# A change to a kernel

A Trainium2 kernel in Tile for eight cores. Each change is traced through the code before it is run; then its result is given, and at the end why.

## The inputs

From the reference program:

~~~python
kernel_name = 'mk_macaron_d1_jaxref_r2_a7ff87'
~~~

The reference program's inputs, by name, type and shape, before any split over the cores:

~~~text
L0_attn_x: bfloat16 [1, 4096, 1024]
L0_attn_W_in: bfloat16 [2048, 1024]
L0_attn_conv_w: bfloat16 [1024, 4]
L0_attn_conv_b: bfloat16 [1024]
L0_attn_W_xproj: bfloat16 [96, 1024]
L0_attn_W_dt: bfloat16 [1024, 64]
L0_attn_b_dt: bfloat16 [1024]
L0_attn_A_log: bfloat16 [1024, 16]
L0_attn_Dskip: bfloat16 [1024]
L0_attn_W_out: bfloat16 [1024, 1024]
L0_ffn_weight: bfloat16 [1024, 1024]
L0_ffn_bias: bfloat16 [1024]
~~~

## The kernel

This version passes the check below. Parts that the changes do not touch are left out, as marked.

~~~python
from contextlib import ExitStack
import concourse.bass as bass
import concourse.tile as tile
from concourse import mybir
from concourse.masks import make_identity
F32 = mybir.dt.float32
BF16 = mybir.dt.bfloat16
F16 = mybir.dt.float16
ALU = mybir.AluOpType
AF = mybir.ActivationFunctionType
AX = mybir.AxisListType
P = 128
D = 1024
KB = D // P
NST = 16
NCH = 4
CT = 1024
GROUP = [list(range(8))]
SEGS = ((0, 0, CT), (1, 0, CT), (2, 0, CT), (3, 0, 512), (3, 512, 512))
NSEG = len(SEGS)
LN_EPS = 1e-5
W_EPS = 1e-10
# ... lines 23 to 36 left out
def kernel(tc, ins, outs):
# ... lines 38 to 43 left out
    bc_d = [nc.dram_tensor(f"bc_scratch{c}", [96, CT], F16) for c in range(NCH)]
    with ExitStack() as es:
        const = es.enter_context(tc.tile_pool(name="const", bufs=1))
        work = es.enter_context(tc.tile_pool(name="work", bufs=2))
        stage = es.enter_context(tc.tile_pool(name="stage", bufs=4))
        scanp = es.enter_context(tc.tile_pool(name="scanp", bufs=3))
        bcp = es.enter_context(tc.tile_pool(name="bcp", bufs=4))
        psw = es.enter_context(tc.tile_pool(name="psw", bufs=2, space=bass.MemoryType.PSUM))
        psy = es.enter_context(tc.tile_pool(name="psy", bufs=1, space=bass.MemoryType.PSUM))
        es.enter_context(tc.manual_schedule())
        def bank(tag, shape=(P, 512), dtp=F32):
            return psw.tile(list(shape), dtp, name="ps_" + tag, tag=tag)
        free = {"PE": 0.0, "ACT": 0.0, "DVE": 0.0, "POOL": 0.0, "SP": 0.0, "DMA": 0.0, "X": 0.0}
        ev = {}
        land = {}
        agents = []
        state = {"lock": None, "table": None}
        chosen = {}
        HOP = 0.2
        class Op:
            def __init__(
                self, eng, dur=0.0, deps=(), sets=None, lat=0.0, table=None, lock=None, unlock=None, dma=0.0, pre=0.0,
                post=0.0,
            ):
                self.alts = [(eng, dur, 0.0)] if isinstance(eng, str) else eng
                self.deps, self.sets, self.lat, self.table = deps, sets, lat, table
                self.lock, self.unlock, self.dma, self.pre, self.post = lock, unlock, dma, pre, post
        def Load(dma, deps=(), sets=None):
            return Op("SP", 0.4, deps=deps, sets=sets, dma=dma, pre=0.95, post=0.95)
        class Agent:
            def __init__(self, gen, prio):
                self.gen, self.prio, self.last = gen, prio, 0.0
                self.req = next(gen)
            def best(self):
                r = self.req
                t = self.last if r.deps == () else 0.0
                for d in r.deps:
                    if d not in ev:
                        return None
                    t = max(t, ev[d])
                if r.lock is not None:
                    if state["lock"] is not None:
                        return None
                    t = max(t, land.get(r.lock, 0.0))
                out = None
                for eng, dur, pen in r.alts:
                    d = dur
                    if eng == "ACT" and r.table and r.table != state["table"]:
                        d += 1.3
                    start = max(t, free[eng])
                    key = start + d + pen
                    if out is None or key < out[0]:
                        out = (key, start, d, eng)
                return out
        def run():
            while agents:
                pick = None
                for a in agents:
                    b = a.best()
                    if b is None:
                        continue
                    k = (b[1], a.prio)
                    if pick is None or k < pick[0]:
                        pick = (k, a, b)
                assert pick is not None, [a.req.deps for a in agents]
                _, a, (_, start, d, eng) = pick
                r = a.req
                a.last = start + d + r.lat
                if eng != "X":
                    free[eng] = start + d
                    a.last += HOP
                if r.dma:
                    free["DMA"] = max(start + d + r.pre, free["DMA"]) + r.dma
                    a.last = free["DMA"] + r.post + HOP
                if r.sets:
                    ev[r.sets] = a.last
                if eng == "ACT" and r.table:
                    state["table"] = r.table
# ... lines 122 to 129 left out
                except StopIteration:
                    agents.remove(a)
        def collective(shared_outs, bodies, names, stream, dma, shared_ins=(), afters=None, gate=()):
            yield Op("POOL", 0.15, deps=gate, sets=names[0] + "sig", lock=stream, dma=0.02, pre=0.35, post=0.35)
            with tc.collective(
                replica_groups=GROUP, shared_outs=shared_outs, shared_ins=list(shared_ins), sems=len(bodies), stream=stream
            ) as cc:
                for i, (body, name) in enumerate(zip(bodies, names)):
                    deps = (names[0] + "sig",) + ((afters[i],) if afters else ())
                    yield Op(
                        "POOL", 0.12, deps=deps, sets=name, dma=dma[i] if isinstance(dma, tuple) else dma, pre=0.35, post=0.2,
                        unlock=stream if i == len(bodies) - 1 else None,
                    )
                    body(cc, cc.sems[i])
        def send_op(out, in_, **kw):
            def body(cc, sem):
                inc = cc.remote_dma_broadcast_einops(out, in_, remote_sem=sem, **kw)
                cc.wait_inc(sem, inc, acquire=[out])
            return body
        def a2a(out, in_, name, stream, after, gate, dma=0.75, pat="R P S F -> S P R F"):
            return collective([out], [send_op(out, in_, rearrange=pat)], [name], stream, dma, afters=[after], gate=gate)
        def allgather(outs_, ins_, names, stream, dma, afters=None, gate=()):
            return collective(
                outs_, [send_op(o, i, repeat="R P F -> S P R F") for o, i in zip(outs_, ins_)], names, stream, dma,
                afters=afters, gate=gate,
            )
        wfn = bcp.tile([P, KB, P], BF16, name="wfn", tag="cc")
        xt = [stage.tile([P, D], BF16, name="xt") for _ in range(NCH)]
        winn = bcp.tile([P, 2 * KB, P], BF16, name="winn", tag="bb")
        won = bcp.tile([P, KB, P], BF16, name="won", tag="cc")
# ... lines 160 to 163 left out
        def load_col(name, key, w=1):
            raw = const.tile([P, w], BF16, name=name + "_r")
            src = ins[key]
            if w == 1:
                src = src.unsqueeze(1)
            nc.sync.dma_start(raw[:], src)
            return raw, const.tile([P, w], F32, name=name)
        cols = {}
        for name, key, w in (
            ("cw", "L0_attn_conv_w", 4), ("cb", "L0_attn_conv_b", 1), ("bdt", "L0_attn_b_dt", 1),
            ("alog", "L0_attn_A_log", NST), ("dsk", "L0_attn_Dskip", 1),
        ):
            cols[name] = load_col(name, key, w)
        wxn = const.tile([96, P], BF16, name="wxn")
        nc.sync.dma_start(wxn[:], ins["L0_attn_W_xproj"])
        wdn = const.tile([P, 64], BF16, name="wdn")
        nc.sync.dma_start(wdn[:], ins["L0_attn_W_dt"])
        biasr = const.tile([P, D], BF16, name="biasr")
        nc.gpsimd.memset(biasr[:], 0.0)
        nc.sync.dma_start(biasr[0:1, :], ins["L0_ffn_bias"].unsqueeze(0))
        ident = const.tile([P, P], BF16, name="ident")
        make_identity(nc, ident[:])
        ones = const.tile([P, P], F32, name="ones")
        nc.vector.memset(ones[:], 0.5 / (D * D))
        mhalf = const.tile([P, 1], F32, name="mhalf")
        nc.vector.memset(mhalf[:], -0.5)
        ident16 = const.tile([P, P], F16, name="ident16")
        nc.vector.tensor_copy(ident16[:], ident[:])
        e0 = const.tile([P, P], BF16, name="e0")
        nc.vector.memset(e0[:], 0.0)
        nc.vector.memset(e0[0:1, :], 0.5)
        wxT = const.tile([P, 96], BF16, name="wxT")
        wdT = const.tile([96, P], BF16, name="wdT")
        nc.vector.memset(wdT[:], 0.0)
        amat = const.tile([P, NST], F32, name="amat")
        cdiag = const.tile([P, 4, P], BF16, name="cdiag")
        ddiag = const.tile([P, P], BF16, name="ddiag")
        cw, cb, bdt, alog, dsk = (cols[k][1] for k in ("cw", "cb", "bdt", "alog", "dsk"))
        wfT = const.tile([P, KB, D], BF16, name="wfT")
        winu = const.tile([P, KB, D], BF16, name="winu")
        winz = const.tile([P, KB, D], BF16, name="winz")
        woutT = const.tile([P, KB, D], BF16, name="woutT")
        acc = const.tile([P, 2], F32, name="acc")
        accs = const.tile([P, 8, 2], F32, name="accs")
        th = const.tile([P, 1], F32, name="th")
        nth = const.tile([P, 1], F32, name="nth")
        sh = const.tile([P, 1], F32, name="sh")
        wsh = {
            "f": work.tile([P, D], BF16, name="wshf", tag="x2", bufs=2),
            "u": work.tile([P, D], BF16, name="wshu", tag="xnTc", bufs=1),
            "z": work.tile([P, D], BF16, name="wshz", tag="yT", bufs=1),
            "o": work.tile([P, D], BF16, name="wsho", tag="yr", bufs=1),
        }
        def scale_chain():
            yield Op("DVE", 0.65, deps=("wfn",), sets="acc0")
            nc.vector.tensor_reduce(
                acc[:, 0:1], wfn[:, 0:4, :], axis=AX.XY, op=ALU.add, apply_absolute_value=True
            )
            yield Op("ACT", 0.6, deps=("wfn",), sets="acc1")
            junk = work.tile([P, 512], BF16, name="junk", tag="uT", bufs=1)
            nc.scalar.activation(
                junk[:], wfn[:, 4:8, :].rearrange("p b i -> p (b i)"), AF.Abs, accum_out=acc[:, 1:2]
            )
        def late_loads():
# ... lines 228 to 236 left out
            for c in range(2, NCH):
# ... lines 238 to 240 left out
                else:
                    for cs, lo, w in SEGS:
                        if cs == c:
# ... lines 244 to 246 left out
                            )
        def transposed(src, key, tag, sets, deps, nev=1):
            yield Op("PE", 0.9, deps=deps, sets=sets + "pt")
            pt = bank(tag, (P, KB, P), BF16)
            for j in range(KB):
                nc.tensor.transpose(pt[:, j, :], src[:, j, :], ident[:])
            w = KB // nev
            for h in range(nev):
                yield Op("ACT", 0.9 / nev + 0.05, deps=(sets + "pt",), sets=sets + (str(h) if nev > 1 else ""))
                nc.scalar.copy(
                    wsh[key][:, h * w * P : (h + 1) * w * P],
                    pt[:, h * w : (h + 1) * w, :].rearrange("p b i -> p (b i)"),
                )
        def ternarise():
# ... lines 261 to 271 left out
            tern = work.tile([P, KB, P], BF16, name="tern", tag="xnTa", bufs=1)
            tl = work.tile([P, KB, P], BF16, name="tl", tag="x1nT")
# ... lines 274 to 286 left out
        def small_consts():
# ... lines 288 to 291 left out
            nc.scalar.activation(amat[:], alog[:], AF.Exp)
            yield Op("DVE", 1.0)
            nc.vector.tensor_scalar_mul(amat[:], amat[:], -1.0)
            for k in range(4):
                nc.vector.tensor_scalar_mul(cdiag[:, k, :], ident[:], cw[:, k : k + 1])
            nc.vector.tensor_scalar_mul(ddiag[:], ident[:], dsk[:, 0:1])
            yield Op("PE", 0.3)
            pt = bank("pb", (P, P), BF16)
            nc.tensor.transpose(pt[:, :96], wxn[:], ident[:96, :96])
            pt2 = bank("pb", (P, P), BF16)
            nc.tensor.transpose(pt2[:64, :], wdn[:], ident[:])
            yield Op("ACT", 0.4, sets="consts")
            nc.scalar.copy(wxT[:], pt[:, :96])
            nc.scalar.copy(wdT[:64, :], pt2[:64, :])
        def stats_dve(halves, tag, key):
            st = work.tile([P, 2, 6], F32, name="st" + tag)
            for h in range(2):
                nc.vector.bn_stats(st[:, h, :], halves[h])
            mv = work.tile([P, 2], F32, name="mv" + tag)
            nc.vector.bn_aggr(mv[:], st[:])
            rs = work.tile([P, 1], F32, name="rs" + tag)
            nc.vector.tensor_scalar(rs[:], mv[:, 1:2], LN_EPS, None, ALU.add)
            return mv[:, 0:1], rs[:], 1.0
        def stats_sums(sq, tag, rows):
            sm = work.tile([P, 2], F32, name="sm" + tag)[:rows, :]
            nc.vector.tensor_tensor(sm, sq[:, 0:2], sq[:, 2:4], ALU.add)
            nsq = work.tile([P, 1], F32, name="nsq" + tag)[:rows, :]
            nc.vector.tensor_scalar(nsq, sm[:, 0:1], -1.0 / (D * D), sm[:, 0:1], ALU.mult, ALU.mult)
            rs = work.tile([P, 1], F32, name="rs" + tag)[:rows, :]
            nc.vector.scalar_tensor_tensor(rs, sm[:, 1:2], LN_EPS, nsq, ALU.add, ALU.add)
            return sm[:, 0:1], rs, 1.0 / D
        def normalise(halves, mean, rs, mdiv, scale_ap, name, dtp, tag, key, xn=None, rows=P):
            yield Op("POOL", 0.5, sets=key + "p")
            nc.gpsimd.tensor_tensor(rs, rs, mhalf[:rows, :], ALU.pow)
            yield Op("DVE", 0.5, deps=(key + "p",) + (("sh",) if scale_ap is not None else ()))
            if scale_ap is not None:
                nc.vector.tensor_scalar(rs, rs, scale_ap[:rows, :], None, ALU.mult)
            nm = work.tile([P, 1], F32, name="nm" + tag)[:rows, :]
            nc.vector.tensor_scalar(nm, mean, -mdiv, rs, ALU.mult, ALU.mult)
            if xn is None:
                xn = work.tile([P, D], dtp, name="xn" + tag, bufs=1)[:rows, :]
            yield Op([("ACT", 1.33, 0.0), ("DVE", 1.44 if dtp == F16 else 0.7, 1.0)])
            for h in range(2):
                dst = xn[:, h * 512 : h * 512 + 512]
                if chosen["eng"] == "ACT":
                    nc.scalar.activation(dst, halves[h], AF.Identity, bias=nm, scale=rs)
                else:
                    nc.vector.tensor_scalar(dst, halves[h], rs, nm, ALU.mult, ALU.add)
            yield Op("PE", 0.7)
            pt = bank(tag, (P, KB, P), dtp)
            idt = ident if dtp == BF16 else ident16
            for j in range(KB):
                nc.tensor.transpose(pt[:, j, :rows], xn[:, j * P : j * P + P], idt[:rows, :rows])
            yield Op("ACT", 0.9 if rows == P else 0.5, sets=key)
            xnT = work.tile([P, KB, P], dtp, name=name, bufs=2 if name == "x1nT" else 1)
            nc.scalar.copy(xnT[:, :, :rows], pt[:, :, :rows])
            return xnT
        def evac_norm(pss, evs, dst, name, scale_ap, dtp, src_psum, tag, key, ptag, rows=P):
            sq = work.tile([P, 4], F32, name="sq" + ptag)[:rows, :]
            xn = work.tile([P, D], dtp, name="xn" + ptag, bufs=1)[:rows, :]
            dst = dst[:rows, :]
            pss = [p[:rows, :] for p in pss]
            for h in range(2):
                sl = slice(h * 512, h * 512 + 512)
                yield Op("ACT", 0.5, deps=(evs[h],), sets=key + f"s{h}")
                nc.scalar.activation(dst[:, sl], pss[h], AF.Copy, accum_out=sq[:, 2 * h : 2 * h + 1])
                yield Op("ACT", 0.5, sets=key + f"q{h}")
                nc.scalar.activation(
                    xn[:, sl], pss[h], AF.Square, scale=1.0 / 32.0, accum_out=sq[:, 2 * h + 1 : 2 * h + 2]
                )
            yield Op("DVE", 0.6, deps=(key + "s1", key + "q1"))
            mean, rs, mdiv = stats_sums(sq, ptag, rows)
            halves = pss if src_psum else halves_of(dst)
            return (yield from normalise(halves, mean, rs, mdiv, scale_ap, name, dtp, ptag, key, xn, rows))
        def halves_of(t):
            return [t[:, 0:512], t[:, 512:1024]]
        def ffn_half(src, xnT, h, tag):
            sl = slice(h * 512, h * 512 + 512)
            ps = bank(tag)
            nc.tensor.matmul(ps[:], e0[:], biasr[:, sl], start=True, stop=False)
            nc.tensor.matmul(ps[:], ident[:], src[:, sl], start=False, stop=False)
            for k in range(KB):
                nc.tensor.matmul(ps[:], xnT[:, k, :], wfT[:, k, sl], start=False, stop=(k == KB - 1))
            return ps
        x1nTs, ubufs, zTs, ucs, dts, dtus, yps = {}, {}, {}, {}, {}, {}, {}
        def proj_half(w, x1nT, h, tag):
            ps = bank(tag, (P, 4, P))
            for j in range(4):
                ob = h * 4 + j
                for k in range(KB):
                    nc.tensor.matmul(
                        ps[:, j, :], w[:, k, ob * P : ob * P + P], x1nT[:, k, :], start=(k == 0), stop=(k == KB - 1)
                    )
            return ps
        ln1 = {}
        def ln1_stats():
            for c in range(NCH):
                yield Op("DVE", 1.65, deps=(f"xt{c}",), sets=f"ln1{c}")
                ln1[c] = stats_dve(halves_of(xt[c]), f"l{c}", None)
        def stage_a(c, gate=()):
            k = f"a{c}"
            x1 = xt[c]
            yield Op("X", 0.0, deps=gate + (f"ln1{c}",))
            mean, rs, mdiv = ln1[c]
            xnT = yield from normalise(halves_of(x1), mean, rs, mdiv, sh[:, 0:1], "xnTa", BF16, "pa", k + "xn")
            yield Op("PE", 2.9, deps=(k + "xn", "wfT0"), sets=k + "f0")
            pss = [ffn_half(x1, xnT, 0, "pa")]
            yield Op("PE", 2.9, deps=(k + "xn", "wfT1"), sets=k + "f1")
            pss.append(ffn_half(x1, xnT, 1, "pa"))
            x1nT = yield from evac_norm(
                pss, (k + "f0", k + "f1"), x1, "x1nT", None, F16, True, "x1nT", k + "x1n", "pa"
            )
            x1nTs[c] = x1nT
            uT = work.tile([P, KB, P], F16, name="uT", bufs=1)
            yield Op("PE", 2.6, deps=(k + "x1n", "winu"), sets=k + "u0")
            p0 = proj_half(winu, x1nT, 0, "pa")
            yield Op("PE", 2.6, deps=(k + "x1n",), sets=k + "u1")
            p1 = proj_half(winu, x1nT, 1, "pa")
            def evac():
                yield Op("ACT", 0.5, deps=(k + "u0",))
                nc.scalar.copy(uT[:, 0:4, :], p0[:])
                yield Op("ACT", 0.5, deps=(k + "u1",), sets=k + "u")
                nc.scalar.copy(uT[:, 4:8, :], p1[:])
            agents.append(Agent(evac(), 2))
            if c >= 2:
                yield Op("X", 0.0, deps=(k + "u1", f"b{c - 1}cv"))
            ub = work.tile([P, 16 + CT], F16, name="ub")
            ubufs[c] = ub
            segs = [s for s in SEGS if s[0] == c]
            if len(segs) == 1:
                yield from a2a(
                    ub[:, 16:].rearrange("p (r f) -> p r f", r=8), uT[:], k + "ub", "ub", k + "u", (k + "u1",)
                )
            else:
                outs_, bodies = [], []
                for _, lo, w in segs:
                    t = w // 8
                    o = ub[:, 16 + lo : 16 + lo + w].rearrange("p (r f) -> p r f", r=8)
                    outs_.append(o)
                    bodies.append(
                        send_op(o, uT[:, :, lo // 8 : lo // 8 + t], rearrange="R P S F -> S P R F")
                    )
                names = [k + f"ub_{i}" for i in range(len(segs) - 1)] + [k + "ub"]
                yield from collective(
                    outs_, bodies, names, "ub", 0.5, afters=[k + "u"] * len(segs), gate=(k + "u1",)
                )
        zps = {}
        def stage_z(c, fin, gate=()):
            k = f"z{c}"
            yield Op("PE", 2.6, deps=gate + ("winz",) + ((f"c{c - 2}yg",) if c >= 2 else ()), sets=k + "0")
            zps[c] = [proj_half(winz, x1nTs[c], 0, "pa")]
            yield Op("PE", 2.6, sets=k + "1")
            zps[c].append(proj_half(winz, x1nTs[c], 1, "pa"))
            if fin:
                yield Op("ACT", 1.14, table="silu", sets=k)
                silu_z(c)
        def silu_z(c):
            zT = stage.tile([P, KB, P], F16, name="zT", bufs=2)
            zTs[c] = zT
            for h in range(2):
                nc.scalar.activation(zT[:, h * 4 : h * 4 + 4, :], zps[c][h][:], AF.Silu)
        def stage_b(c, with_z=True, gate=()):
# ... lines 454 to 472 left out
            uc = work.tile([P, CT], F16, name="uc")
# ... lines 474 to 484 left out
            pr = work.tile([96, CT], F16, name="pr", bufs=1)
            def evac():
                yield Op("ACT", 1.0, deps=(k + "px",), sets=k + "pr")
                for h in range(2):
                    nc.scalar.copy(pr[:, h * 512 : h * 512 + 512], pxs[h][:96, :])
            agents.append(Agent(evac(), 0))
            shd = work.tile([12, CT], F16, name="shd", bufs=1)
            def rs_body(cc, sem):
                inc = cc.remote_dma_broadcast_einops(
                    shd[:], pr[:], remote_sem=sem, reduce="R (S p) f -> S p f", op=ALU.add
                )
                cc.wait_inc(sem, inc, acquire=[shd[:]], acquire_for_writing=[pr[:]])
            xd = work.tile([96, CT], F16, name="xd", bufs=1)
            bcd = bc_d[c][:, :]
# ... lines 499 to 507 left out
            for h in range(2):
                ps = bank("pb")
                nc.tensor.matmul(ps[:], wdT[:], xd[:, h * 512 : h * 512 + 512], start=True, stop=True)
                pds.append(ps)
            yield Op(
                "ACT", 1.14, table="softplus", deps=(k + "pd",) + ((f"da{(c - 1) * NST - 1}",) if c >= 2 else ()),
                sets=k + "dt",
            )
            dt = work.tile([P, CT], F32, name="dt")
            dts[c] = dt
            for h in range(2):
                nc.scalar.activation(dt[:, h * 512 : h * 512 + 512], pds[h][:], AF.Softplus, bias=bdt[:, 0:1])
            yield Op(
                "DVE", 1.14, deps=(k + "dt",) + ((f"b_{(c - 1) * NST - 1}",) if c >= 2 else ()), sets=k + "dtu"
            )
            dtu = work.tile([P, CT], BF16, name="dtu")
            nc.vector.tensor_tensor(dtu[:], uc[:], dt[:], ALU.mult)
            dtus[c] = dtu
        def stage_c(g):
            c, lo, w_seg = SEGS[g]
            k = f"c{g}"
            T, t0 = w_seg // 8, lo // 8
            yT = work.tile([P, CT], BF16, name="yT", tag="yT", bufs=1)
            def evac():
                yield Op("ACT", w_seg / 1024.0, deps=(f"y{g * NST + NST - 1}",), sets=k + "y")
                for o in range(0, w_seg, 512):
                    nc.scalar.copy(yT[:, o : o + 512], yps[g][:, lo + o : lo + o + 512])
            yield Op("X", 0.0, deps=(f"s{g * NST + NST - 1}",) + ((f"c{g - 1}yg",) if g else ()))
            agents.append(Agent(evac(), 1))
            yr = work.tile([P, 8, P], BF16, name="yr", tag="yr", bufs=1)[:, :, :T]
# ... lines 538 to 543 left out
            nc.vector.tensor_tensor(yr, yr, zTs[c][:, :, t0 : t0 + T], ALU.mult)
            pss = []
            for h in range(2):
                sl = slice(h * 512, h * 512 + 512)
                yield Op(
                    "PE", 2.7, deps=(k + "yg", "woutT") + ((f"c{g - 2}g3",) if g >= 2 else ())
                    + ((f"c{g - 1}e3",) if g else ()), sets=k + f"o{h}",
                )
                ps = bank("pc")
                nc.tensor.matmul(ps[:T, :], ident[:, t0 : t0 + T], xt[c][:, sl], start=True, stop=False)
                for kk in range(KB):
                    nc.tensor.matmul(ps[:T, :], yr[:, kk, :], woutT[:, kk, sl], start=False, stop=(kk == KB - 1))
                pss.append(ps)
            x2 = work.tile([P, D], BF16, name="x2", tag="x2", bufs=2)[:T, :]
            xnT = yield from evac_norm(
                pss, (k + "o0", k + "o1"), x2, "xnTc", sh[:, 0:1], BF16, False, "xnTc", k + "xn", "pc", T
            )
            last = g == NSEG - 1
            np_ = 4
            w = D // np_
            def ffn_part(i):
                sl = slice(i * w, i * w + w)
                ps = bank("pc")[:T, :w]
                nc.tensor.matmul(ps, e0[:, :T], biasr[:, sl], start=True, stop=False)
                nc.tensor.matmul(ps, ident[:T, :T], x2[:, sl], start=False, stop=False)
                for kk in range(KB):
                    nc.tensor.matmul(ps, xnT[:, kk, :T], wfT[:, kk, sl], start=False, stop=(kk == KB - 1))
                return ps
            def chain():
                pf = {}
                for i in range(np_):
                    yield Op(
                        "PE", 5.8 / np_, deps=(k + "xn",) + ((k + f"e{i - 2}",) if i >= 2 else ()), sets=k + f"f{i}"
                    )
                    pf[i] = ffn_part(i)
                    if i >= 1:
                        yield Op("ACT", 1.0 / np_ + 0.1, deps=(k + f"f{i - 1}",), sets=k + f"e{i - 1}")
                        nc.scalar.copy(x2[:, (i - 1) * w : i * w], pf[i - 1])
                yield Op("ACT", 1.0 / np_ + 0.1, deps=(k + f"f{np_ - 1}",), sets=k + f"e{np_ - 1}")
                nc.scalar.copy(x2[:, D - w : D], pf[np_ - 1])
            def store(i, og):
                base = c * CT + lo
                nc.sync.dma_start(
                    out_d[base : base + w_seg, i * w : i * w + w].rearrange("(r p) f -> p r f", p=T), og
                )
            if last:
                ogs = [
                    bcp.tile([P, 8, w], BF16, name="ogl", tag="bb" if i % 2 else "cc")[:T, :, :] for i in range(np_)
# ... lines 592 to 598 left out
                def stores():
                    for i in range(np_):
                        yield Load(1.6 * T / P, deps=(names[i],))
                        store(i, ogs[i])
                agents.append(Agent(stores(), 1))
                yield from ag
            else:
                def outputs():
                    for i in range(0, np_, 2):
                        prev = f"c{g}st{i - 1}" if i else (f"c{g - 1}st{np_ - 1}" if g else None)
                        yield Op("X", 0.0, deps=(k + f"e{i + 1}",) + ((prev,) if prev else ()))
                        ogs = [work.tile([P, 8, w], BF16, name="og", bufs=2)[:T, :, :] for _ in range(2)]
                        yield from allgather(
                            ogs, [x2[:, j * w : j * w + w] for j in (i, i + 1)],
                            [k + f"g{i}", k + f"g{i + 1}"], "og", 1.5 * T / P, afters=[k + f"e{i}", k + f"e{i + 1}"],
                            gate=(k + f"e{i + 1}",),
                        )
                        for j in range(2):
                            yield Load(1.6 * T / P, deps=(k + f"g{i + j}",), sets=k + f"st{i + j}")
                            store(i + j, ogs[j])
                agents.append(Agent(chain(), 1))
                agents.append(Agent(outputs(), 1))
        bbs, ccs, das, bs, hcs, hhs, hstate = {}, {}, {}, {}, {}, {}, {}
        NG = NSEG * NST
        NDA, NB, NHH, NHC = 4, 4, 3, 3
        def unit(g):
            c, lo, w = SEGS[g // NST]
            return c, g % NST, slice(lo, lo + w), w
        groups, group_of = [], {}
        for sg, (_, _, w_) in enumerate(SEGS):
            per = 2 * CT // w_
            for n_ in range(0, NST, per):
                for m_ in range(per):
                    group_of[sg * NST + n_ + m_] = (len(groups), m_)
                groups.append((sg, n_, per))
        def loads_agent():
            for q, (sg, n, per) in enumerate(groups):
                c, lo, w = SEGS[sg]
                deps = (f"b{c}ag",)
                old = groups[q - 4] if q >= 4 else None
                last_use = old[0] * NST + old[1] + old[2] - 1 if old else None
                ahead = (f"s{sg * NST + n - 5}",) if q >= 3 else ()
                for rows, name, tag, use, store in ((64, "bb", "bb", "b_", bbs), (80, "cc", "cc", "hc", ccs)):
                    yield Load(1.6, deps=deps + ahead + ((f"{use}{last_use}",) if old else ()), sets=f"{name}{q}")
                    t = bcp.tile([P, 2 * CT], F16, name=name, tag=tag)[:].rearrange("p (m w) -> p m w", w=w)
                    nc.sync.dma_start(t, bc_d[c][rows + n : rows + n + per, lo : lo + w].partition_broadcast(P))
                    store[q] = t
        def da_agent():
            for g in range(NG):
                c, n, sl, w = unit(g)
                yield Op(
                    "ACT", 0.2 + 0.84 * w / CT, deps=(f"b{c}dt",) + ((f"s{g - NDA}",) if g >= NDA else ()),
                    table="exp", sets=f"da{g}",
                )
                da = scanp.tile([P, CT], F32, name="da", bufs=NDA)[:, :w]
                nc.scalar.activation(da, dts[c][:, sl], AF.Exp, scale=amat[:, n : n + 1])
                das[g] = da
        def b_agent():
            for g in range(NG):
                c, n, sl, w = unit(g)
                q, m = group_of[g]
                yield Op(
                    [("POOL", 0.05 + 2.08 * w / CT, 0.0), ("DVE", 0.07 + 0.53 * w / CT, 2.0 * w / CT)],
                    deps=(f"b{c}dtu", f"bb{q}") + ((f"s{g - NB}",) if g >= NB else ()), sets=f"b_{g}",
                )
                eng = nc.gpsimd if chosen["eng"] == "POOL" else nc.vector
                b = scanp.tile([P, CT], BF16, name="b", bufs=NB)[:, :w]
                eng.tensor_tensor(b, dtus[c][:, sl], bbs[q][:, m, :], ALU.mult)
                bs[g] = b
        def s_agent():
            for g in range(NG):
                c, n, sl, w = unit(g)
                sg = g // NST
                yield Op(
                    "DVE", 0.13 + 2.13 * w / CT, deps=(f"da{g}", f"b_{g}")
                    + ((f"hc{g - NHH}",) if g >= NHH else ())
                    + ((f"hs{min(g - NHH, NG - NST - 1)}",) if g >= NHH else ())
                    + ((f"hs{g - NST}",) if g >= NST else ()),
                    sets=f"s{g}",
                )
                if n == 0 and sg < NSEG - 1:
                    hstate[sg] = work.tile([P, NST], F32, name="hs")
                hh = scanp.tile([P, CT], BF16, name="hh", bufs=NHH)[:, :w]
                init = 0.0 if sg == 0 else hstate[sg - 1][:, n : n + 1]
                nc.vector.tensor_tensor_scan(hh, das.pop(g), bs.pop(g), init, ALU.mult, ALU.add)
                hcs[g] = hh
                hhs[g] = hh
        def hs_agent():
            for g in range(NG - NST):
                c, n, sl, w = unit(g)
                yield Op("ACT", 0.15, deps=(f"s{g}",), sets=f"hs{g}")
                nc.scalar.copy(hstate[g // NST][:, n : n + 1], hhs.pop(g)[:, w - 1 : w])
        def hc_agent():
            for g in range(NG):
                c, n, sl, w = unit(g)
                q, m = group_of[g]
                yield Op(
                    "POOL", 2.08 * w / CT, deps=(f"s{g}", f"cc{q}") + ((f"y{g - NHC}",) if g >= NHC else ()),
                    sets=f"hc{g}",
                )
                hh = hcs[g]
                hc = scanp.tile([P, CT], BF16, name="hc", bufs=NHC)[:, :w]
                nc.gpsimd.tensor_tensor(hc, hh, ccs[q][:, m, :], ALU.mult)
                hcs[g] = hc
        def y_agent():
            for g in range(NG):
                c, n, sl, w = unit(g)
                sg = g // NST
                yield Op(
                    "PE", 0.6 * w / CT,
                    deps=(f"hc{g}",) + ((f"c{sg - 1}y",) if n == 0 and sg and sl.start == 0 else ()), sets=f"y{g}",
                )
                if n == 0:
                    if sl.start == 0:
                        py = psy.tile([P, CT], F32, name="py")
                    else:
                        py = yps[sg - 1]
                    yps[sg] = py
                    for o in range(sl.start, sl.stop, 512):
                        so = slice(o, o + 512)
                        nc.tensor.matmul(py[:, so], ddiag[:], ucs[c][:, so], start=True, stop=False)
                hc = hcs.pop(g)
                for o in range(0, w, 512):
                    so = slice(sl.start + o, sl.start + o + 512)
                    nc.tensor.matmul(
                        yps[sg][:, so], ident[:], hc[:, o : o + 512], start=False, stop=(n == NST - 1)
                    )
        def seq(*gens):
            for g in gens:
                yield from g
        def start_of(c):
            return (f"s{c * NST}",)
# ... lines 731 to 748 left out
        for gen, prio in (
            (bch, 0), (seq(*(stage_c(g) for g in range(NSEG))), 1), (az, 2), (s_agent(), 3), (hc_agent(), 4),
            (b_agent(), 5), (da_agent(), 6), (y_agent(), 7), (loads_agent(), 8), (seq(scale_ag, wag, wag_o), -1),
            (seq(scale_chain(), ternarise(), small_consts()), -2), (late_loads(), 3), (ln1_stats(), 2),
            (hs_agent(), -3),
            (transposed(winn[:, 0:KB, :], "u", "pa", "wshu", ("winun",)), 1),
# ... lines 755 to 765 left out
~~~

## The check

Each version is built for the chip and then run in the instruction-level simulator with its race detector on. The run must end, and the outputs must be finite and agree with the reference within bounds. A version can fail by a data race, a semaphore race, a deadlock, NaN or inf, wrong values, a read of memory that it has not written, or a refusal by the build. The simulator fills memory that was never written with NaN and refuses most reads of bytes that still belong to an earlier tile. Tile gives a tile its slot at its first write; tiles of one tag take their slots in the order in which the code first writes them, while other ready work may be reordered; a deadlock over slots is found when the kernel is built.

## Change 1, to the kernel above

~~~diff
--- before.py
+++ after.py
@@ -63,11 +63,12 @@
         class Op:
             def __init__(
                 self, eng, dur=0.0, deps=(), sets=None, lat=0.0, table=None, lock=None, unlock=None, dma=0.0, pre=0.0,
-                post=0.0,
+                post=0.0, prio=None,
             ):
                 self.alts = [(eng, dur, 0.0)] if isinstance(eng, str) else eng
                 self.deps, self.sets, self.lat, self.table = deps, sets, lat, table
                 self.lock, self.unlock, self.dma, self.pre, self.post = lock, unlock, dma, pre, post
+                self.prio = prio
         def Load(dma, deps=(), sets=None):
             return Op("SP", 0.4, deps=deps, sets=sets, dma=dma, pre=0.95, post=0.95)
         class Agent:
@@ -102,7 +103,7 @@
                     b = a.best()
                     if b is None:
                         continue
-                    k = (b[1], a.prio)
+                    k = (b[1], a.prio if a.req.prio is None else a.req.prio)
                     if pick is None or k < pick[0]:
                         pick = (k, a, b)
                 assert pick is not None, [a.req.deps for a in agents]
@@ -303,40 +304,32 @@
             yield Op("ACT", 0.4, sets="consts")
             nc.scalar.copy(wxT[:], pt[:, :96])
             nc.scalar.copy(wdT[:64, :], pt2[:64, :])
-        def stats_dve(halves, tag, key):
-            st = work.tile([P, 2, 6], F32, name="st" + tag)
+        def rstd(var, scale_ap, rows, tag):
+            rs = work.tile([P, 1], F32, name="rs" + tag)[:rows, :]
+            nc.gpsimd.tensor_scalar(rs, var, LN_EPS, None, ALU.add)
+            nc.gpsimd.tensor_tensor(rs, rs, mhalf[:rows, :], ALU.pow)
+            if scale_ap is not None:
+                nc.gpsimd.tensor_tensor(rs, rs, scale_ap[:rows, :], ALU.mult)
+            return rs
+        def shift_of(mean, rs, mdiv, rows, tag):
+            nm = work.tile([P, 1], F32, name="nm" + tag)[:rows, :]
+            nc.gpsimd.tensor_scalar(nm, mean, -mdiv, rs, ALU.mult, ALU.mult)
+            return nm
+        def stats_bn(halves, tag, rows=P):
+            st = work.tile([P, 2, 6], F32, name="st" + tag)[:rows, :, :]
             for h in range(2):
                 nc.vector.bn_stats(st[:, h, :], halves[h])
-            mv = work.tile([P, 2], F32, name="mv" + tag)
-            nc.vector.bn_aggr(mv[:], st[:])
-            rs = work.tile([P, 1], F32, name="rs" + tag)
-            nc.vector.tensor_scalar(rs[:], mv[:, 1:2], LN_EPS, None, ALU.add)
-            return mv[:, 0:1], rs[:], 1.0
-        def stats_sums(sq, tag, rows):
-            sm = work.tile([P, 2], F32, name="sm" + tag)[:rows, :]
-            nc.vector.tensor_tensor(sm, sq[:, 0:2], sq[:, 2:4], ALU.add)
-            nsq = work.tile([P, 1], F32, name="nsq" + tag)[:rows, :]
-            nc.vector.tensor_scalar(nsq, sm[:, 0:1], -1.0 / (D * D), sm[:, 0:1], ALU.mult, ALU.mult)
-            rs = work.tile([P, 1], F32, name="rs" + tag)[:rows, :]
-            nc.vector.scalar_tensor_tensor(rs, sm[:, 1:2], LN_EPS, nsq, ALU.add, ALU.add)
-            return sm[:, 0:1], rs, 1.0 / D
-        def normalise(halves, mean, rs, mdiv, scale_ap, name, dtp, tag, key, xn=None, rows=P):
-            yield Op("POOL", 0.5, sets=key + "p")
-            nc.gpsimd.tensor_tensor(rs, rs, mhalf[:rows, :], ALU.pow)
-            yield Op("DVE", 0.5, deps=(key + "p",) + (("sh",) if scale_ap is not None else ()))
-            if scale_ap is not None:
-                nc.vector.tensor_scalar(rs, rs, scale_ap[:rows, :], None, ALU.mult)
-            nm = work.tile([P, 1], F32, name="nm" + tag)[:rows, :]
-            nc.vector.tensor_scalar(nm, mean, -mdiv, rs, ALU.mult, ALU.mult)
-            if xn is None:
-                xn = work.tile([P, D], dtp, name="xn" + tag, bufs=1)[:rows, :]
-            yield Op([("ACT", 1.33, 0.0), ("DVE", 1.44 if dtp == F16 else 0.7, 1.0)])
-            for h in range(2):
-                dst = xn[:, h * 512 : h * 512 + 512]
-                if chosen["eng"] == "ACT":
-                    nc.scalar.activation(dst, halves[h], AF.Identity, bias=nm, scale=rs)
-                else:
-                    nc.vector.tensor_scalar(dst, halves[h], rs, nm, ALU.mult, ALU.add)
+            mv = work.tile([P, 2], F32, name="mv" + tag)[:rows, :]
+            nc.vector.bn_aggr(mv, st)
+            return mv
+        def from_sums(sm, scale_ap, rows, tag):
+            var = work.tile([P, 1], F32, name="nsq" + tag)[:rows, :]
+            nc.gpsimd.tensor_tensor(var, sm[:, 0:1], sm[:, 0:1], ALU.mult)
+            nc.gpsimd.tensor_scalar(var, var, -1.0 / (D * D), None, ALU.mult)
+            nc.gpsimd.tensor_tensor(var, var, sm[:, 1:2], ALU.add)
+            rs = rstd(var, scale_ap, rows, tag)
+            return rs, shift_of(sm[:, 0:1], rs, 1.0 / D, rows, tag)
+        def transpose_out(xn, dtp, name, tag, key, rows):
             yield Op("PE", 0.7)
             pt = bank(tag, (P, KB, P), dtp)
             idt = ident if dtp == BF16 else ident16
@@ -346,9 +339,18 @@
             xnT = work.tile([P, KB, P], dtp, name=name, bufs=2 if name == "x1nT" else 1)
             nc.scalar.copy(xnT[:, :, :rows], pt[:, :, :rows])
             return xnT
+        def normalise(halves, rs, nm, name, dtp, tag, key, xn, rows=P):
+            yield Op([("ACT", 1.33, 0.0), ("DVE", 1.44 if dtp == F16 else 0.7, 1.0)])
+            for h in range(2):
+                dst = xn[:, h * 512 : h * 512 + 512]
+                if chosen["eng"] == "ACT":
+                    nc.scalar.activation(dst, halves[h], AF.Identity, bias=nm, scale=rs)
+                else:
+                    nc.vector.tensor_scalar(dst, halves[h], rs, nm, ALU.mult, ALU.add)
+            return (yield from transpose_out(xn, dtp, name, tag, key, rows))
         def evac_norm(pss, evs, dst, name, scale_ap, dtp, src_psum, tag, key, ptag, rows=P):
             sq = work.tile([P, 4], F32, name="sq" + ptag)[:rows, :]
-            xn = work.tile([P, D], dtp, name="xn" + ptag, bufs=1)[:rows, :]
+            xn = work.tile([P, D], dtp, name="xn" + ptag + ("h" if dtp == F16 else ""), tag="xn" + ptag, bufs=1)[:rows, :]
             dst = dst[:rows, :]
             pss = [p[:rows, :] for p in pss]
             for h in range(2):
@@ -359,10 +361,53 @@
                 nc.scalar.activation(
                     xn[:, sl], pss[h], AF.Square, scale=1.0 / 32.0, accum_out=sq[:, 2 * h + 1 : 2 * h + 2]
                 )
-            yield Op("DVE", 0.6, deps=(key + "s1", key + "q1"))
-            mean, rs, mdiv = stats_sums(sq, ptag, rows)
+            yield Op("POOL", 1.85, deps=(key + "s1", key + "q1"))
+            sm = work.tile([P, 2], F32, name="sm" + ptag)[:rows, :]
+            nc.gpsimd.tensor_tensor(sm, sq[:, 0:2], sq[:, 2:4], ALU.add)
+            rs, nm = from_sums(sm, scale_ap, rows, ptag)
             halves = pss if src_psum else halves_of(dst)
-            return (yield from normalise(halves, mean, rs, mdiv, scale_ap, name, dtp, ptag, key, xn, rows))
+            return (yield from normalise(halves, rs, nm, name, dtp, tag, key, xn, rows))
+        def evac_norm_last(pss, evs, dst, name, scale_ap, key, rows):
+            pss = [p[:rows, :] for p in pss]
+            xn = work.tile([P, D], BF16, name="xnpc", bufs=1)[:rows, :]
+            def copies():
+                for h in range(2):
+                    yield Op("ACT", 0.57, deps=(evs[h],))
+                    nc.scalar.copy(dst[:, h * 512 : h * 512 + 512], pss[h])
+            agents.append(Agent(copies(), 1))
+            st = work.tile([P, 2, 6], F32, name="stc")[:rows, :, :]
+            for h in range(2):
+                yield Op("DVE", 0.65, deps=(evs[h],))
+                nc.vector.bn_stats(st[:, h, :], pss[h])
+            yield Op("DVE", 0.2)
+            mv = work.tile([P, 2], F32, name="mvc")[:rows, :]
+            nc.vector.bn_aggr(mv, st)
+            yield Op("POOL", 1.2, sets=key + "st")
+            rs = rstd(mv[:, 1:2], scale_ap, rows, "c")
+            nm = shift_of(mv[:, 0:1], rs, 1.0, rows, "c")
+            def right():
+                yield Op("DVE", 0.65, deps=(key + "st",), sets=key + "n1")
+                nc.vector.tensor_scalar(xn[:, 512:], pss[1], rs, nm, ALU.mult, ALU.add)
+            agents.append(Agent(right(), 1))
+            yield Op("ACT", 0.57, sets=key + "n0")
+            nc.scalar.activation(xn[:, :512], pss[0], AF.Identity, bias=nm, scale=rs)
+            xnT = work.tile([P, KB, P], BF16, name=name, bufs=1)
+            pts = []
+            for h in range(2):
+                yield Op("PE", 0.35, deps=(key + f"n{h}",), sets=key + f"t{h}")
+                pt = bank("pb" if h else "pa", (P, 4, P), BF16)
+                for j in range(4):
+                    o = (h * 4 + j) * P
+                    nc.tensor.transpose(pt[:, j, :rows], xn[:, o : o + P], ident[:rows, :rows])
+                pts.append(pt)
+            def left():
+                yield Op("ACT", 0.4, deps=(key + "t0",), sets=key + "e0")
+                nc.scalar.copy(xnT[:, 0:4, :rows], pts[0][:, :, :rows])
+            agents.append(Agent(left(), 1))
+            yield Op("DVE", 0.4, deps=(key + "t1",), sets=key + "e1")
+            nc.vector.tensor_copy(xnT[:, 4:8, :rows], pts[1][:, :, :rows])
+            yield Op("X", 0.0, deps=(key + "e0", key + "e1"), sets=key)
+            return xnT
         def halves_of(t):
             return [t[:, 0:512], t[:, 512:1024]]
         def ffn_half(src, xnT, h, tag):
@@ -385,21 +430,41 @@
             return ps
         ln1 = {}
         def ln1_stats():
-            for c in range(NCH):
-                yield Op("DVE", 1.65, deps=(f"xt{c}",), sets=f"ln1{c}")
-                ln1[c] = stats_dve(halves_of(xt[c]), f"l{c}", None)
+            yield Op("DVE", 1.65, deps=("xt0",))
+            mv = stats_bn(halves_of(xt[0]), "l0")
+            yield Op("POOL", 0.8, sets="ln10")
+            ln1[0] = (mv[:, 0:1], rstd(mv[:, 1:2], None, P, "l0"))
+            for c in range(1, NCH):
+                sm = work.tile([P, 2], F32, name=f"sml{c}")
+                yield Op("ACT", 1.1, deps=(f"xt{c}",))
+                junk = work.tile([P, D], BF16, name="junk", tag="x2", bufs=2)
+                nc.scalar.activation(junk[:], xt[c][:], AF.Copy, accum_out=sm[:, 0:1])
+                yield Op("ACT", 1.1)
+                junk = work.tile([P, D], BF16, name="junk", tag="x2", bufs=2)
+                nc.scalar.activation(junk[:], xt[c][:], AF.Square, scale=1.0 / 32.0, accum_out=sm[:, 1:2])
+                yield Op("POOL", 1.6, deps=(f"a{c - 1}f1",), sets=f"ln1{c}")
+                ln1[c] = from_sums(sm, sh[:, 0:1], P, f"l{c}")
         def stage_a(c, gate=()):
             k = f"a{c}"
             x1 = xt[c]
-            yield Op("X", 0.0, deps=gate + (f"ln1{c}",))
-            mean, rs, mdiv = ln1[c]
-            xnT = yield from normalise(halves_of(x1), mean, rs, mdiv, sh[:, 0:1], "xnTa", BF16, "pa", k + "xn")
+            if c == 0:
+                yield Op("DVE", 0.45, deps=("ln10", "sh"))
+                mean, rs = ln1[0]
+                nc.vector.tensor_scalar(rs, rs, sh[:, 0:1], None, ALU.mult)
+                nm = work.tile([P, 1], F32, name="nml0")
+                nc.vector.tensor_scalar(nm[:], mean, -1.0, rs, ALU.mult, ALU.mult)
+                nm = nm[:]
+            else:
+                yield Op("X", 0.0, deps=gate + (f"ln1{c}",))
+                rs, nm = ln1[c]
+            xn = work.tile([P, D], BF16, name="xnpa", bufs=1)
+            xnT = yield from normalise(halves_of(x1), rs, nm, "xnTa", BF16, "pa", k + "xn", xn)
             yield Op("PE", 2.9, deps=(k + "xn", "wfT0"), sets=k + "f0")
             pss = [ffn_half(x1, xnT, 0, "pa")]
             yield Op("PE", 2.9, deps=(k + "xn", "wfT1"), sets=k + "f1")
             pss.append(ffn_half(x1, xnT, 1, "pa"))
             x1nT = yield from evac_norm(
-                pss, (k + "f0", k + "f1"), x1, "x1nT", None, F16, True, "x1nT", k + "x1n", "pa"
+                pss, (k + "f0", k + "f1"), x1, "x1nT", None, F16, True, "pa", k + "x1n", "pa"
             )
             x1nTs[c] = x1nT
             uT = work.tile([P, KB, P], F16, name="uT", bufs=1)
@@ -518,7 +583,7 @@
             for h in range(2):
                 nc.scalar.activation(dt[:, h * 512 : h * 512 + 512], pds[h][:], AF.Softplus, bias=bdt[:, 0:1])
             yield Op(
-                "DVE", 1.14, deps=(k + "dt",) + ((f"b_{(c - 1) * NST - 1}",) if c >= 2 else ()), sets=k + "dtu"
+                "DVE", 0.7, deps=(k + "dt",) + ((f"b_{(c - 1) * NST - 1}",) if c >= 2 else ()), sets=k + "dtu"
             )
             dtu = work.tile([P, CT], BF16, name="dtu")
             nc.vector.tensor_tensor(dtu[:], uc[:], dt[:], ALU.mult)
@@ -555,10 +620,13 @@
                     nc.tensor.matmul(ps[:T, :], yr[:, kk, :], woutT[:, kk, sl], start=False, stop=(kk == KB - 1))
                 pss.append(ps)
             x2 = work.tile([P, D], BF16, name="x2", tag="x2", bufs=2)[:T, :]
-            xnT = yield from evac_norm(
-                pss, (k + "o0", k + "o1"), x2, "xnTc", sh[:, 0:1], BF16, False, "xnTc", k + "xn", "pc", T
-            )
             last = g == NSEG - 1
+            if last:
+                xnT = yield from evac_norm_last(pss, (k + "o0", k + "o1"), x2, "xnTc", sh[:, 0:1], k + "xn", T)
+            else:
+                xnT = yield from evac_norm(
+                    pss, (k + "o0", k + "o1"), x2, "xnTc", sh[:, 0:1], BF16, False, "pc", k + "xn", "pc", T
+                )
             np_ = 4
             w = D // np_
             def ffn_part(i):
@@ -631,6 +699,10 @@
                 for m_ in range(per):
                     group_of[sg * NST + n_ + m_] = (len(groups), m_)
                 groups.append((sg, n_, per))
+        def prio_of(g):
+            return 0.5 if g >= NG - NST else None
+        def late(g, pen):
+            return pen if g < NG - 3 else 0.0
         def loads_agent():
             for q, (sg, n, per) in enumerate(groups):
                 c, lo, w = SEGS[sg]
@@ -648,7 +720,7 @@
                 c, n, sl, w = unit(g)
                 yield Op(
                     "ACT", 0.2 + 0.84 * w / CT, deps=(f"b{c}dt",) + ((f"s{g - NDA}",) if g >= NDA else ()),
-                    table="exp", sets=f"da{g}",
+                    table="exp", sets=f"da{g}", prio=prio_of(g),
                 )
                 da = scanp.tile([P, CT], F32, name="da", bufs=NDA)[:, :w]
                 nc.scalar.activation(da, dts[c][:, sl], AF.Exp, scale=amat[:, n : n + 1])
@@ -659,7 +731,7 @@
                 q, m = group_of[g]
                 yield Op(
                     [("POOL", 0.05 + 2.08 * w / CT, 0.0), ("DVE", 0.07 + 0.53 * w / CT, 2.0 * w / CT)],
-                    deps=(f"b{c}dtu", f"bb{q}") + ((f"s{g - NB}",) if g >= NB else ()), sets=f"b_{g}",
+                    deps=(f"b{c}dtu", f"bb{q}") + ((f"s{g - NB}",) if g >= NB else ()), sets=f"b_{g}", prio=prio_of(g),
                 )
                 eng = nc.gpsimd if chosen["eng"] == "POOL" else nc.vector
                 b = scanp.tile([P, CT], BF16, name="b", bufs=NB)[:, :w]
@@ -674,7 +746,7 @@
                     + ((f"hc{g - NHH}",) if g >= NHH else ())
                     + ((f"hs{min(g - NHH, NG - NST - 1)}",) if g >= NHH else ())
                     + ((f"hs{g - NST}",) if g >= NST else ()),
-                    sets=f"s{g}",
+                    sets=f"s{g}", prio=prio_of(g),
                 )
                 if n == 0 and sg < NSEG - 1:
                     hstate[sg] = work.tile([P, NST], F32, name="hs")
@@ -693,12 +765,13 @@
                 c, n, sl, w = unit(g)
                 q, m = group_of[g]
                 yield Op(
-                    "POOL", 2.08 * w / CT, deps=(f"s{g}", f"cc{q}") + ((f"y{g - NHC}",) if g >= NHC else ()),
-                    sets=f"hc{g}",
-                )
+                    [("POOL", 0.05 + 2.08 * w / CT, 0.0), ("DVE", 0.07 + 0.53 * w / CT, late(g, 2.0 * w / CT))],
+                    deps=(f"s{g}", f"cc{q}") + ((f"y{g - NHC}",) if g >= NHC else ()), sets=f"hc{g}", prio=prio_of(g),
+                )
+                eng = nc.gpsimd if chosen["eng"] == "POOL" else nc.vector
                 hh = hcs[g]
                 hc = scanp.tile([P, CT], BF16, name="hc", bufs=NHC)[:, :w]
-                nc.gpsimd.tensor_tensor(hc, hh, ccs[q][:, m, :], ALU.mult)
+                eng.tensor_tensor(hc, hh, ccs[q][:, m, :], ALU.mult)
                 hcs[g] = hc
         def y_agent():
             for g in range(NG):
@@ -707,6 +780,7 @@
                 yield Op(
                     "PE", 0.6 * w / CT,
                     deps=(f"hc{g}",) + ((f"c{sg - 1}y",) if n == 0 and sg and sl.start == 0 else ()), sets=f"y{g}",
+                    prio=prio_of(g),
                 )
                 if n == 0:
                     if sl.start == 0:
~~~

### Trace

1. The hunks, in order.
 - `Op` gains `prio`, and `run` uses it as the tie key in place of `a.prio`.
 - `stats_dve`, `stats_sums` and the old `normalise` give way to `rstd`, `shift_of`, `stats_bn`, `from_sums`, `transpose_out` and a shorter `normalise`. The [P,1] arithmetic moves to GpSimd, in tags `rs*`, `nm*`, `nsq*`.
 - `evac_norm` names its F16 tile `xnpah` but keeps tag `xnpa`, and does its statistics on GpSimd.
 - `evac_norm_last` is new: tags `stc`, `mvc`, `rsc`, `nmc`, `xnpc`, `xnTc`, and banks `pa` and `pb`.
 - `ln1_stats` takes sums on ScalarE for c=1..3, with `junk` in tag `x2`.
 - `stage_a` creates `xn` itself; its bank tag argument becomes `pa`.
 - The `dtu` duration changes; `stage_c` takes the new function when g=4.
 - `prio_of` and `late` are added; `hc` may now run on VectorE.

2. Bank tags. The old `evac_norm` passed `ptag` to `normalise`; the new one passes `tag`, and the calls now give `"pa"` and `"pc"`. No `x1nT` or `xnTc` bank appears. PSUM stays at 2 each of pa, pb, pc plus the two banks of `py`: 8.

3. Do the sums give the same normalisation? For c=1, column 0 is the sum of x and column 1 is the sum of (x/32)², which is the mean square over 1024. `var` becomes -(sum)²/D² + mean square, then `LN_EPS` is added, raised to -0.5, and multiplied by `sh`. `nm` is sum · (-1/D) · rs. This equals the removed formula. For c=0 the DVE pair multiplies rs by `sh` and uses -1.0 with the bn mean. Values agree.

4. Is `sh` written before `from_sums` reads it? The op for c waits on `a{c-1}f1`; the first is a0f1, which follows the a0 op with deps `("ln10", "sh")`. `xt[c]` is read after `xt{c}` and is overwritten only in `stage_a(c)`, behind `ln1{c}`. Closed.

5. Operand legality. In the new helpers GpSimd touches only `sq`, `sm`, `mv`, `var`, `rs`, `nm`, `sh` and `mhalf`, all SBUF; the Trainium skill bars it from PSUM, and none of these operands lies there. PSUM sources in `evac_norm_last` go to `bn_stats`, `tensor_scalar` and `tensor_copy` on VectorE and to ScalarE. `hc` on VectorE has SBUF inputs starting at partition 0. The rows are 64 for g=4 (512/8); `st`, `mv`, `rs`, `nm` and `xn` are all cut to them.

6. Tag `x2`, two slots: `wshf` holds at most one until it has been sent. The six `junk` tiles are write-only, so each is released when its own activation ends. The first could take one slot and the next the other, and no junk release waits for a later instruction. `x2` of the stage c tiles follows later. No cycle.

7. Tag `xnpa`, one slot: `stage_a` writes the BF16 `xn`, PE transposes it, then f0 and f1, then the Square activations write `xnpah`. All readers of the first are emitted before the first write of the second. The next chunk's `xn` comes after that chunk's transpose in the same generator.

8. `evac_norm_last` emission order. Could `ffn_part(0)`, waiting only for `k+"xn"`, be emitted before `copies` has written `x2`? `xn` needs e0, an ACT op of `left`. `copies` has readiness o0 and o1, both earlier than t0, so its start on ACT is never later than that of `left`. On equal start both have priority 1, and `copies` was appended first. Copy 0 and copy 1 both precede e0, hence the matmul on `x2`.

9. Slots there. `pss` fills both pc banks. Their readers are the copies, `bn_stats`, `right` and n0. t1 waits n1, and t0 waits n0, so all are emitted before the first `ffn_part` asks for a pc bank. `pts` uses pa and pb: zps of chunk 3 were drained by `silu_z`, whose result the previous stage c already used. `xnTc` of g=3 is finished, since o0 waits `c3e3`. The ACT and DVE accesses to one bank are ordered by Tile.

10. Scan tail. `prio_of` alters only ties; g≥64 keeps its dependencies. `hc` on either engine still waits `s{g}`, `cc{q}` and `y{g-3}`; `late` is 0 from g=77, so the last three may prefer DVE. `s{g}` still waits `hc{g-3}` and `hs`, so three `hh` slots suffice. GpSimd statistics between collective steps depend on work emitted earlier, with the same order on each core.

11. SBUF, at 32-byte padding and only from printed tiles. const 71,616; stage 12,288; bcp 32,768; scanp 36,864; large work tiles 57,408; `hs` 128. Sum 211,072. The small statistics tags were 4·128 + 4·64 + 4·64 + 10·64 = 1,664, so 212,736 before. They become stl0 128, mvl0 64, rsl 256, sml 192, nsql 192, nml 256, ten pa/pc tags 640, and stc/mvc/rsc/nmc 320: 2,048, so 213,120. The Trainium skill gives about 208 KiB (212,992) as usable. The growth is 384 bytes and the printed sum lands 128 above that approximate figure.

12. Does step 11 settle a refusal? `stage_b` and `ternarise` are partly left out, and any tile there would already put the earlier version above that figure, so the exact allocation limit cannot be derived. It stays an open risk, not a finding.

13. Weighing. Values, ordering, slots and operand legality close on printed lines. The riskiest new access is the matmul reading `x2` in the last segment, closed by the `copies` agent preceding `left` on ACT and `deps=(key + "e0", key + "e1")`. The strongest remaining doubt is the 384 bytes of extra SBUF. The forecast is a pass, with a build refusal for space as the main alternative.

Verdict before the run: it passes the check (chance of passing: 69 in 100).

### Result

The version was refused by the build.

~~~text
ValueError: Not enough space for pool "bcp" with 32 kb per partition, max_allocated=0 in MemoryType.SB. There was 31.71875 kb per partition left
Pool allocated at kernel.py:58
~~~

## Trying a fix

Steps 11 and 12 left this risk open. The message gives 31.71875 kb, or 32,480 bytes, against the 32,768 of "bcp": 288 bytes short. Step 11's growth of 384 bytes is the trigger. The earlier version therefore had 96 left. Tags of `work` holding only one tile still reserve two slots, so single slots cure it.

~~~diff
--- before.py
+++ after.py
@@ -306,5 +306,5 @@
             nc.scalar.copy(wdT[:64, :], pt2[:64, :])
         def rstd(var, scale_ap, rows, tag):
-            rs = work.tile([P, 1], F32, name="rs" + tag)[:rows, :]
+            rs = work.tile([P, 1], F32, name="rs" + tag, bufs=2 if tag[0] == "p" else 1)[:rows, :]
             nc.gpsimd.tensor_scalar(rs, var, LN_EPS, None, ALU.add)
             nc.gpsimd.tensor_tensor(rs, rs, mhalf[:rows, :], ALU.pow)
@@ -317,8 +317,8 @@
             return nm
         def stats_bn(halves, tag, rows=P):
-            st = work.tile([P, 2, 6], F32, name="st" + tag)[:rows, :, :]
+            st = work.tile([P, 2, 6], F32, name="st" + tag, bufs=1)[:rows, :, :]
             for h in range(2):
                 nc.vector.bn_stats(st[:, h, :], halves[h])
-            mv = work.tile([P, 2], F32, name="mv" + tag)[:rows, :]
+            mv = work.tile([P, 2], F32, name="mv" + tag, bufs=1)[:rows, :]
             nc.vector.bn_aggr(mv, st)
             return mv
@@ -376,10 +376,10 @@
                     nc.scalar.copy(dst[:, h * 512 : h * 512 + 512], pss[h])
             agents.append(Agent(copies(), 1))
-            st = work.tile([P, 2, 6], F32, name="stc")[:rows, :, :]
+            st = work.tile([P, 2, 6], F32, name="stc", bufs=1)[:rows, :, :]
             for h in range(2):
                 yield Op("DVE", 0.65, deps=(evs[h],))
                 nc.vector.bn_stats(st[:, h, :], pss[h])
             yield Op("DVE", 0.2)
-            mv = work.tile([P, 2], F32, name="mvc")[:rows, :]
+            mv = work.tile([P, 2], F32, name="mvc", bufs=1)[:rows, :]
             nc.vector.bn_aggr(mv, st)
             yield Op("POOL", 1.2, sets=key + "st")
@@ -436,5 +436,5 @@
             ln1[0] = (mv[:, 0:1], rstd(mv[:, 1:2], None, P, "l0"))
             for c in range(1, NCH):
-                sm = work.tile([P, 2], F32, name=f"sml{c}")
+                sm = work.tile([P, 2], F32, name=f"sml{c}", bufs=1)
                 yield Op("ACT", 1.1, deps=(f"xt{c}",))
                 junk = work.tile([P, D], BF16, name="junk", tag="x2", bufs=2)
@@ -452,5 +452,5 @@
                 mean, rs = ln1[0]
                 nc.vector.tensor_scalar(rs, rs, sh[:, 0:1], None, ALU.mult)
-                nm = work.tile([P, 1], F32, name="nml0")
+                nm = work.tile([P, 1], F32, name="nml0", bufs=1)
                 nc.vector.tensor_scalar(nm[:], mean, -1.0, rs, ALU.mult, ALU.mult)
                 nm = nm[:]
~~~

Single slots save 64 bytes each on `stl0` and `stc`, and 32 each on `mvl0`, `mvc`, `nml0`, `sml1` to `sml3` and the five tags `rsl0` to `rsl3` and `rsc`: 480 in all. That covers 288 and leaves 192. Each of these tags gets exactly one tile, so no slot wait or deadlock is added. What remains is a fault the space refusal hid, such as a race in the new last segment. Chance of passing: 80 in 100.

The patched version passed the check.

The pass confirms that the patched version fits SBUF and that no second fault stands behind the refusal in this check; it was not run on a chip. The patch cures the shortage and gives up no overlap, since each trimmed tag holds one tile. The seven edits were tested only together. `nsql1` to `nsql3`, `nml1` to `nml3` and `nmc` also hold one tile each and still reserve two slots.

## Why change 1 failed

The deciding rule is capacity. The Trainium skill's SBUF page gives 224 KiB less 16 KiB of descriptor scratch, about 208 KiB per partition, and the build refuses a pool larger than what remains. `bcp` is the last SBUF pool opened, so it meets the shortage although its own lines did not change. Before the change the spare bytes left by the smaller statistics tags protected it.

On a chip. The build refuses this version, so no program exists and nothing reaches a chip.

The trace in hindsight. Step 11's recount of 213,120 stands, and it exceeds the skill's approximate 212,992 by 128. Step 12 then set it aside: "any tile there would already put the earlier version above that figure". That is false. The earlier printed sum of 212,736 is 256 bytes under that figure, so small unprinted tiles could fit.

From the message: without `bcp` the printed sum is 180,352, and adding the 32,480 left gives 212,832. No SBUF tile is among the left-out lines, so that is the space there is, about 160 bytes under 212,992. That makes the earlier total 212,736, the failing one 213,120 and that of the patched version 212,640.

Unprinted tiles can only add, so a printed lower bound above the limit already meant refusal. Step 12 said that the exact limit cannot be derived, though 224 KiB less 16 KiB, about 208 KiB, is the figure to compare with, and the message puts the limit slightly lower. Step 13 then demoted a shortage that is certain on every schedule to "the strongest remaining doubt". Its closing of the other points agrees with the pass of the patched version.

To carry over. When a change adds tags, slots or larger tiles to an SBUF pool, add the padded bytes per partition for all SBUF pools open at the same time, each tag without `offset=` counted as its largest tile times its slots, and compare them with about 212,800. If the printed tiles alone exceed it, forecast a refusal, since hidden tiles can only raise the total.
